# A change to a kernel

A Trainium2 kernel in Tile. Each change is traced through the code before it is run; then its result is given, and at the end why.

## The inputs

From the reference program:

~~~python
kernel_name = 'mk_conv_attn_hybrid_d2_conv_nhwc256_362c03'
~~~

The reference program's inputs, by name, type and shape:

~~~text
x: float32 [1, 64, 64, 256]
L0_conv_W1: float32 [256, 256, 1, 1]
L0_conv_W3: float32 [256, 256, 3, 3]
L0_conv_W5: float32 [256, 256, 5, 5]
L0_conv_Wdw: float32 [768, 1, 3, 3]
L0_conv_Wproj: float32 [256, 256, 1, 1]
L0_conv_temperature: float32 [8, 1, 1]
L1_attn_in_proj_w: float32 [2, 1024, 256]
L1_attn_conv_w: float32 [2, 512, 4]
L1_attn_conv_b: float32 [2, 512]
L1_attn_x_proj_w: float32 [2, 48, 512]
L1_attn_dt_proj_w: float32 [2, 512, 16]
L1_attn_dt_proj_b: float32 [2, 512]
L1_attn_A_log: float32 [2, 512, 16]
L1_attn_Dp: float32 [2, 512]
L1_attn_out_proj_w: float32 [2, 256, 512]
L1_attn_ln_g: float32 [256]
L1_attn_ln_b: float32 [256]
L1_attn_w1: float32 [512, 256]
L1_attn_b1: float32 [512]
L1_attn_w2: float32 [256, 512]
L1_attn_b2: float32 [256]
L1_ffn_Wr: float32 [256, 8]
L1_ffn_br: float32 [8]
L1_ffn_W1: float32 [8, 256, 512]
L1_ffn_b1: float32 [8, 512]
L1_ffn_W2: float32 [8, 512, 256]
L1_ffn_b2: float32 [8, 256]
L1_ffn_gamma: float32 [256]
L1_ffn_beta: float32 [256]
~~~

## The kernel

This version passes the check below. Parts that the changes do not touch are left out, as marked.

~~~python
from contextlib import ExitStack
import concourse.bass as bass
import concourse.tile as tile
from concourse import mybir
from concourse._compat import with_exitstack
from concourse.masks import make_identity
FP = mybir.dt.float32
BF = mybir.dt.bfloat16
I32 = mybir.dt.int32
U32 = mybir.dt.uint32
AF = mybir.ActivationFunctionType
ALU = mybir.AluOpType
# ... lines 13 to 15 left out
P = 128
# ... lines 17 to 19 left out
CT = C // P
N = 512
NCH = NT // N
NB = NT // P
ROWS = N // W
NE = 8
# ... lines 26 to 28 left out
ET = DI // P
DS = 16
# ... lines 31 to 47 left out
    for _ in range(n):
# ... lines 49 to 54 left out
class Ctx:
    def __init__(self, tc, pool, rows, small):
        nc = self.nc = tc.nc
        self.rows = rows
# ... lines 59 to 61 left out
        self.ident = pool.tile([P, P], FP, name="ident")
# ... lines 63 to 74 left out
def layer_norm(cx, pool, new_psum, src, dst, mul=None, rest=0, centred=False, halves=False):
    nc = cx.nc
    xc = src
    def summed(x):
        if halves:
            both = pool.tile([P, N], FP, name="ln_both", tag="ln_rstd", bufs=1)
            nc.vector.tensor_tensor(both, x[:, 0, :], x[:, 1, :], ALU.add)
            yield "PE"
        ps = new_psum()
        if halves:
            nc.tensor.matmul(ps, cx.mean_mat, both, start=True, stop=True)
        else:
            for t in range(CT):
                nc.tensor.matmul(ps, cx.mean_mat, x[:, t, :], start=t == 0, stop=t == CT - 1)
        return ps
    if not centred:
        ps = yield from summed(src)
        yield "DVE"
        xc = pool.tile([P, CT, N], FP, name="ln_xc", tag="ln_xc", bufs=1)
        nc.vector.tensor_tensor(xc, src, ps[:, None, :].to_broadcast([P, CT, N]), ALU.subtract)
    yield "ACT"
    nc.scalar.activation(dst, xc, AF.Square)
    yield "PE"
    ps = yield from summed(dst)
    yield "ACT"
    rstd = pool.tile([P, N], FP, name="ln_rstd", tag="ln_rstd", bufs=1)
    nc.scalar.activation(rstd[0:1, :], ps[0:1, :], AF.Identity, bias=cx.eps[0:1, :])
    row = cx.rows.tile([1, N], FP, name="ln_row", tag="ln_row", bufs=2)
    nc.sync.dma_start(out=row, in_=rstd[0:1, :])
    few = pool.tile([P, N // P], FP, name="ln_few", tag="ln_few", bufs=1)
    nc.sync.dma_start(out=few, in_=row.rearrange("o (p j) -> (o p) j", p=P))
    for at in range(1 + rest):
        yield "POOL" if at == rest else "DMA"
    nc.gpsimd.tensor_tensor(few, few, cx.minus_half, ALU.pow)
    inv = cx.rows.tile([1, N], FP, name="ln_inv", tag="ln_inv", bufs=2)
    nc.sync.dma_start(out=inv.rearrange("o (p j) -> (o p) j", p=P), in_=few)
    nc.sync.dma_start(out=rstd, in_=inv.to_broadcast([P, N]))
    for at in range(1 + rest):
        yield "POOL" if at == rest else "DMA"
    (mul or nc.vector).tensor_tensor(dst, xc, rstd[:, None, :].to_broadcast([P, CT, N]), ALU.mult)
    yield "ACT"
def deviations(cx, few, ps, sq, cols=range(N // P)):
    nc, at = cx.nc, slice(cols[0], cols[-1] + 1)
# ... lines 118 to 124 left out
def spread(cx, ps, diag, few, cols=range(N // P)):
# ... lines 126 to 129 left out
    at = slice(P * cols[0], P * cols[-1] + P)
    cx.nc.tensor.matmul(ps[:, at], cx.mean_mat, diag[:, at], start=True, stop=True)
def conv_phase(cx, xT, w1, w3, w5, temp, qd, kd, vd, uk, uv):
    nc, tc = cx.nc, cx.tc
    HR = 32
    LAG = 24
    TX = W // 4
    with ExitStack() as ctx:
        one = ctx.enter_context(tc.tile_pool(name="a_one", bufs=1))
# ... lines 139 to 143 left out
        pms = ctx.enter_context(tc.tile_pool(name="a_pms", bufs=1, space=PSUM))
# ... lines 145 to 192 left out
            y = tp.tile([P, 4, 32], FP, name="py", tag="t")
            nc.vector.tensor_tensor(y, x, first_of[:, None, :].to_broadcast([P, 4, 32]), ALU.mult)
            ps = pms.tile([P, N], FP, name="ps", tag=f"ps{t}")
# ... lines 196 to 215 left out
        def weights(kind, co, dy, r):
# ... lines 217 to 233 left out
            for i in (3, 5) if kind == "v" else (3,):
                o, store = pair(i)
                w_ = w if i == 3 else w[::-1]
                if kind == "k":
                    madd(x, w_[2], 4.0, w_[0])
                    odd = w_[1]
                else:
# ... lines 241 to 243 left out
                    odd = y
# ... lines 245 to 335 left out
        at = {"load": 0, "job": 0, "used": 0}
# ... lines 337 to 410 left out
        def sides(pad, r0):
            rows = slice(0 if r0 > 1 else r0, r0 + HR)
# ... lines 413 to 472 left out
            ps = pms.tile([P, N], FP, name="ps", tag="ps0")
# ... lines 474 to 478 left out
        def norm_inverse(chunks, ps):
# ... lines 480 to 485 left out
            for j, (_, kind, t, _) in enumerate(chunks):
                back.append(pms.tile([P, N], FP, name="ps", tag=f"ps{j}"))
# ... lines 488 to 519 left out
        with tc.manual_schedule(engines=ORDERED):
# ... lines 521 to 534 left out
            ps = pms.tile([P, N], FP, name="ps", tag="ps0")
# ... lines 536 to 542 left out
            ps = pms.tile([P, N], FP, name="ps", tag="ps1")
# ... lines 544 to 567 left out
            first = inputs("k", 0)
# ... lines 569 to 651 left out
class Early:
    def __init__(self, cx, pool, w_in, w_x, w_dt):
        nc = self.nc = cx.nc
        self.cx, self.pool = cx, pool
# ... lines 656 to 669 left out
    def wide(self, nm):
        return self.pool.tile([P, ET, N + 3], FP, name=nm, tag="wide")
    def stage(self, ud, pair):
        nc, cx = self.nc, self.cx
# ... lines 674 to 710 left out
def attention_phase(cx, early, xT, wproj, qd, kd, vd, x1d, ud):
    nc, tc = cx.nc, cx.tc
    with ExitStack() as ctx:
        one = ctx.enter_context(tc.tile_pool(name="b_one", bufs=1))
        qp = ctx.enter_context(tc.tile_pool(name="b_q", bufs=2))
        ep = ctx.enter_context(tc.tile_pool(name="b_e", bufs=10))
        sp = ctx.enter_context(tc.tile_pool(name="b_s", bufs=4))
        sm = ctx.enter_context(tc.tile_pool(name="b_sm", bufs=1))
        wp = ctx.enter_context(tc.tile_pool(name="b_w", bufs=4))
        op = ctx.enter_context(tc.tile_pool(name="b_o", bufs=2))
        tl = ctx.enter_context(tc.tile_pool(name="b_tl", bufs=1))
# ... lines 722 to 734 left out
        now, held = [0], [False]
# ... lines 736 to 745 left out
        def project(c, oT):
# ... lines 747 to 749 left out
            x1 = tl.tile([P, CT, N], FP, name="x1", tag="x1")
# ... lines 751 to 766 left out
        def add(xs, ys, out=None, first=False):
            out = out or [(wp if first else sp).tile([P, 2, N], FP, name="s", tag="s") for _ in xs]
            for x, y, z in zip(xs, ys, out):
                nc.vector.tensor_tensor(z, x, y, ALU.add)
            return out
# ... lines 772 to 781 left out
        def gather(g, kb, ss):
# ... lines 783 to 786 left out
            else:
                for x, y in zip(g.sums[0], ss):
                    nc.gpsimd.dma_start(out=x, in_=y, accum_op=ALU.add)
        def sum_up(g):
            g.den = bank("den", 1)
            for h in range(4):
                for ss in g.sums:
                    nc.tensor.matmul(
                        g.den[32 * h : 32 * h + 32, :], ones, ss[h // 2][:, h % 2, :],
                        start=ss is g.sums[0], stop=ss is g.sums[-1],
# ... lines 797 to 801 left out
            else:
                turning.append(turn(g, rs))
        def turn(g, rs):
            nc.scalar.copy(rs, g.den)
            rows = cx.rows.tile([4, N], FP, name="den_rows", tag="den_rows", bufs=2)
            for h in range(4):
                nc.sync.dma_start(out=rows[h : h + 1, :], in_=rs[32 * h : 32 * h + 1, :])
            yield
            few = sm.tile([P, 4 * N // P], FP, name="den_few", tag="den_few")
            nc.sync.dma_start(out=few, in_=rows.rearrange("h (p j) -> (h p) j", j=4 * N // P))
            yield
            nc.vector.reciprocal(few, few)
            back = cx.rows.tile([4, N], FP, name="den_back", tag="den_back", bufs=2)
            nc.sync.dma_start(out=back.rearrange("h (p j) -> (h p) j", j=4 * N // P), in_=few)
# ... lines 816 to 818 left out
        def divide(g, rs):
            nc.vector.tensor_tensor(g.oT[:, g.t, :], g.o, rs, ALU.mult)
            if g.t == CT - 1 and not g.last:
                queue.append(project(g.c, g.oT))
# ... lines 823 to 825 left out
        early.load()
        load_kv(1)
        nc.sync.dma_start(out=wpj, in_=wproj)
        for c in range(NCH):
# ... lines 830 to 833 left out
            for t in range(CT):
                g, sums = Group(c, t, oT), None
                for kb in range(NB):
# ... lines 837 to 844 left out
                    for i in range(2):
                        e = ep.tile([P, 2, N], FP, name="e", tag="e")
                        nc.scalar.activation(e, ps[i], AF.Exp)
                        es.append(e)
# ... lines 849 to 856 left out
                    if kb % 8 == 1:
                        sums = add(last[2], es, None, kb == 1)
                    elif kb % 8:
                        add(sums, es, sums)
                    if kb % 8 == 7:
                        gather(g, kb, sums)
# ... lines 863 to 865 left out
                    if turning and kb in (7, 9, 11, 18) and not step(turning[0]):
                        turning.pop(0)
                    if (c, t, kb) == (NCH - 2, 1, 12):
                        queue.append(early.stage(ud, pair))
                    if queue and (held[0] or kb % 2 and 6 < kb < 30):
                        held[0] = False
                        if not step(queue[0]):
                            queue.pop(0)
# ... lines 874 to 877 left out
def general_attention_phase(cx, xT, wproj, over, qs, qd, kd, vd, md, x1d, ud):
    nc, tc = cx.nc, cx.tc
    with tc.tile_pool(name="g_q", bufs=2) as pool:
# ... lines 881 to 885 left out
    with ExitStack() as ctx:
        one = ctx.enter_context(tc.tile_pool(name="g_one", bufs=1))
        kbp = ctx.enter_context(tc.tile_pool(name="g_kb", bufs=1))
        ep = ctx.enter_context(tc.tile_pool(name="g_e", bufs=4))
        sm = ctx.enter_context(tc.tile_pool(name="g_sm", bufs=2))
        tl = ctx.enter_context(tc.tile_pool(name="g_tl", bufs=1))
        psc = ctx.enter_context(tc.tile_pool(name="g_psc", bufs=2, space=PSUM))
        pav = ctx.enter_context(tc.tile_pool(name="g_pav", bufs=2, space=PSUM))
        pmx = ctx.enter_context(tc.tile_pool(name="g_pmx", bufs=1, space=PSUM))
# ... lines 895 to 912 left out
        def rows(p, h):
            r = 64 * (p % 2) + 32 * h
            return slice(r, r + 32)
        def load_pair(p):
            i = p % 2
            for h in range(2):
                nc.sync.dma_start(out=kz[i][64 * h : 64 * h + 32, :], in_=kd[p // 2][rows(p, h), :])
# ... lines 920 to 922 left out
        def maxima(p):
# ... lines 924 to 927 left out
            def load_q(c):
                for h in range(2):
                    nc.gpsimd.dma_start(
                        out=qb[c % 3][64 * h : 64 * h + 32, h, :], in_=qd[p // 2][rows(p, h), N * c : N * c + N]
# ... lines 932 to 949 left out
            nc.tensor.transpose(ps[0:64, 0, 0:P], nmx.rearrange("p h b -> p (h b)"), cx.ident)
# ... lines 951 to 954 left out
        def project(c):
            xr = tl.tile([P, CT, N], FP, name="xr", tag="xr")
# ... lines 957 to 966 left out
            x1 = tl.tile([P, CT, N], FP, name="x1", tag="x1")
            nc.vector.tensor_tensor(x1, xr, ps, ALU.add)
            nc.sync.dma_start(out=x1d[c], in_=x1)
            yield
            u = tl.tile([P, CT, N], FP, name="u", tag="u")
            yield from layer_norm(cx, tl, lambda: pmx.tile([P, 2, N], FP, name="mx", tag="mx")[:, 0, :], x1, u)
            nc.sync.dma_start(out=ud[c], in_=u)
            yield
        def load_qx(p, c):
            q_t = qx[c % 3]
            for h in range(2):
                nc.sync.dma_start(
                    out=q_t[64 * h : 64 * h + 32, h, :], in_=qd[p // 2][rows(p, h), N * c : N * c + N]
# ... lines 980 to 986 left out
        for p in range(4):
# ... lines 988 to 991 left out
            for c in range(NCH):
# ... lines 993 to 1017 left out
                for h in range(2):
                    nc.vector.reciprocal(rs[64 * h : 64 * h + 32, :], av[64 * h + 32 : 64 * h + 64, :])
                    nc.vector.tensor_tensor(
                        oT[rows(p, h), p // 2, N * c : N * c + N],
# ... lines 1022 to 1027 left out
def mamba_phase(cx, early, w_in, w_x, w_out, w1, w2, x1d, ud, bcd, dtd, x2d, u2d, usum):
    nc, tc = cx.nc, cx.tc
    with ExitStack() as ctx:
        one = ctx.enter_context(tc.tile_pool(name="c_one", bufs=1))
        pr = ctx.enter_context(tc.tile_pool(name="c_pr", bufs=2))
        sp = ctx.enter_context(tc.tile_pool(name="c_sp", bufs=1))
        bcp = ctx.enter_context(tc.tile_pool(name="c_bc", bufs=5))
        dtp = ctx.enter_context(tc.tile_pool(name="c_dt", bufs=3))
        up = ctx.enter_context(tc.tile_pool(name="c_u", bufs=3))
        hp = ctx.enter_context(tc.tile_pool(name="c_h", bufs=4))
        ip = ctx.enter_context(tc.tile_pool(name="c_i", bufs=2))
        tl = ctx.enter_context(tc.tile_pool(name="c_tl", bufs=1))
        pda = ctx.enter_context(tc.tile_pool(name="c_pda", bufs=2, space=PSUM))
        py = ctx.enter_context(tc.tile_pool(name="c_py", bufs=1, space=PSUM))
# ... lines 1042 to 1046 left out
        odd = one.tile([P, 2], FP, name="odd")
        nc.vector.tensor_reduce(odd, cx.ident.rearrange("p (a b) -> p b a", b=2), AX.X, ALU.add)
        nc.vector.tensor_scalar(odd[:, 1:2], odd[:, 1:2], 1e33, None, ALU.mult)
        nc.vector.memset(odd[:, 0:1], 0.0)
        for d in range(2):
            for lst, have, src, shape, nm in (
                (win, early.win, w_in, [P, CT, 2 * DI], "win"), (wx, early.wx, w_x, [P, ET, DR + 2 * DS], "wx"),
                (wout, None, w_out, [P, ET, C], "wout"),
            ):
                if d == 0 and have is not None:
                    lst.append(have)
                    continue
                t_ = one.tile(shape, FP, name=f"{nm}{d}")
                nc.sync.dma_start(out=t_, in_=src[d])
                lst.append(t_)
            aneg.append(one.tile([P, ET * DS], FP, name=f"aneg{d}"))
            halo.append(halos[:, d])
            st = one.tile([P, DI // 32, SQ], FP, name=f"state{d}")
            nc.vector.memset(st, 0.0)
            state.append(st)
            if d == 0:
                taps.append(early.taps)
                continue
            tp = one.tile([P, ET * 4, P], FP, name=f"taps{d}")
            diagonals(cx, tp, d)
            taps.append(tp)
        wdt = early.wdt
# ... lines 1074 to 1078 left out
        for d in range(2):
            for e in range(ET):
                nc.vector.tensor_scalar(
                    skip[d][:, e, :].rearrange("q (j p) -> q j p", j=4), cx.ident.rearrange("q (p j) -> q j p", j=4),
# ... lines 1083 to 1088 left out
        def mm_psum():
            return pmm.tile([P, N], FP, name="mm", tag="mm")
        def tl_psum():
            return ptl.tile([P, N], FP, name="tl", tag="tl")
        def in_proj(d, u, e):
            ps = mm_psum()
            for t in range(CT):
                nc.tensor.matmul(
                    ps, win[d][:, t, P * e : P * e + P], u[:, t, ::-1] if d else u[:, t, :],
                    start=t == 0, stop=t == CT - 1,
                )
            return ps
        def load_u(i):
            c, d = divmod(i, 2)
            u = early.new_u()
            nc.sync.dma_start(out=u, in_=ud[NCH - 1 - c if d else c])
            gots[i] = {"u": u}
        def in_pair(q, e):
            return [in_proj(q % 2, gots[q]["u"], e), in_proj(q % 2, gots[q]["u"], e + 1)]
        def few():
            return sp.tile([P, N], FP, name="few", tag="few", bufs=3)
        def prepare(q):
            d, got = q % 2, gots[q]
            ps = in_pair(q, 0)
            yield
            yield
            xp = early.wide("xp")
            nc.scalar.copy(xp[:, :, 0:3], halo[d])
            for v in range(2):
                nc.scalar.copy(xp[:, v, 3:], ps[v])
            ps = in_pair(q, 2)
            yield
            yield
            for v in range(2):
                nc.scalar.copy(xp[:, 2 + v, 3:], ps[v])
            nc.scalar.copy(halo[d], xp[:, :, N : N + 3])
            for _ in range(4):
                yield
            xc = None
            for e in range(ET + 1):
                if e > 0:
                    xc = got["xc"] = xc or pr.tile([P, ET, N], FP, name="xc", tag="xc")
                    nc.scalar.activation(xc[:, e - 1, :], ps, AF.Identity, bias=cx.col(f"convb{d}", e - 1))
                if e < ET:
                    ps = mm_psum()
                    for k in range(4):
                        nc.tensor.matmul(
                            ps, taps[d][:, 4 * e + k, :], xp[:, e, k : k + N], start=k == 0, stop=k == 3
                        )
                yield
            nc.scalar.activation(xc, xc, AF.Silu)
            exp_and_log()
            yield
            ps = mm_psum()
# ... lines 1143 to 1160 stand in the diff
                    ps = mm_psum()
                    nc.tensor.matmul(ps, wdt[r, P * e : P * e + P], xd[r, :], start=True, stop=True)
# ... lines 1163 to 1211 stand in the diff
                eng.tensor_tensor(dt[:, e, 0:1], dt[:, e, 0:1], odd[:, 1:2], ALU.add)
                for w, piece in enumerate((dt[:, e, :], x)):
                    nc.sync.dma_start(out=dtd[2 * q + w][e].rearrange("p j n -> (p j) n"), in_=piece)
        def load_first(q, h):
            t_ = got_first[q, h] = ip.tile([P, 4, 2], FP, name="first_r", tag="first_r", bufs=1)
            rows = first_rows.pop((q, h)).rearrange("(c j) e -> c (j e)", j=4)
            nc.sync.dma_start(out=t_.rearrange("p j e -> p (j e)"), in_=rows[:, None].to_broadcast([32, 4, 8]))
        def carry(q, h, part):
            tiles = slice(2 * h, 2 * h + 2)
            if part == 0:
                x = brought[q, h] = ip.tile([P, 2, 2, SQ], FP, name="brought", tag="in")
                first = got_first.pop((q, h)).rearrange("p (a b) e -> p e a b", b=2)[:, :, :, 1]
                a = aneg[q % 2].rearrange("p (e a b k) -> p e a b k", e=ET, a=2, b=2)[:, tiles, :, 1, :]
                nc.gpsimd.tensor_tensor(x, a, first[..., None].to_broadcast([P, 2, 2, SQ]), ALU.mult)
            elif part == 1:
                nc.scalar.activation(brought[q, h], brought[q, h], AF.Exp)
            else:
                old = state[q % 2].rearrange("p (e a b) k -> p e a b k", a=2, b=2)[:, tiles, :, 1, :]
                nc.gpsimd.tensor_tensor(brought[q, h], brought[q, h], old, ALU.mult)
        def load_bc(i, k):
            tiles = []
            for nm, r in (("b", 0), ("c", DS)):
                t_ = bcp.tile([P, N], FP, name=nm, tag=nm)
                rows = bcd[i][r : r + DS, :].rearrange("(s k) n -> k s n", s=4)[k]
                nc.sync.dma_start(out=t_, in_=rows[None].to_broadcast([32, 4, N]))
                tiles.append(t_)
            bcs[i, k] = tiles
        def load_dt(i, e, j):
            tiles = []
            for v, nm in enumerate(("dtr", "dtxr")):
                t_ = dtp.tile([P, 2, N], FP, name=nm, tag=nm)
                rows = dtd[2 * i + v][e, :, j : j + 2, :].rearrange("p j n -> p (j n)")
                nc.sync.dma_start(
                    out=t_.rearrange("p j n -> p (j n)"), in_=rows[:, None].to_broadcast([32, 4, 2 * N])
                )
                tiles.append(t_)
            dts[i, e, j] = tiles
        def output(i):
            c, d = divmod(i, 2)
            g = gots[i]["xc"]
            if d == 0:
                m_of[c] = tl.tile([P, CT, N], FP, name="m", tag="m", bufs=2)
            for co in range(CT):
                ps = mm_psum()
                for f in range(ET):
                    nc.tensor.matmul(
                        ps, wout[d][:, f, P * co : P * co + P], g[:, f, :], start=f == 0, stop=f == ET - 1
                    )
                yield
                if d == 0:
                    nc.scalar.copy(m_of[c][:, co, :], ps)
                else:
                    nc.vector.tensor_tensor(m_of[c][:, co, :], m_of[c][:, co, :], ps, ALU.add)
            yield
# ... lines 1266 to 1281 stand in the diff
            ]
            for f in range(FT):
                ps = tl_psum()
                for t in range(CT):
                    nc.tensor.matmul(ps, w1s[:, t, P * f : P * f + P], hn[:, t, :], start=t == 0, stop=t == CT - 1)
                yield "ACT"
                a = a1[f // 2][:, f % 2, :]
                nc.scalar.activation(a, ps, AF.Identity, scale=0.01, bias=b1c[:, f : f + 1])
                yield "PE"
                nc.vector.scalar_tensor_tensor(a, ps, cx.col("b1", f), a, ALU.add, ALU.max)
            x2 = m
            for co in range(CT):
                ps = tl_psum()
# ... lines 1295 to 1298 left out
                yield "DMA"
                yield "PE"
# ... lines 1301 to 1304 left out
            u2 = tl.tile([P, CT, N], FP, name="u2", tag="hn")
            yield from layer_norm(cx, tl, tl_psum, x2, u2, nc.gpsimd, 2)
            nc.sync.dma_start(out=u2d[c], in_=u2)
            nc.vector.tensor_reduce(usum[:, :, c : c + 1], u2, AX.X, ALU.add)
            yield "DMA"
        def start():
            got, xp = gots[0], early.xp
            x1 = tl.tile([P, CT, N], FP, name="x1", tag="a1b")
            nc.gpsimd.dma_start(out=x1, in_=x1d[NCH - 1])
            un = tl.tile([P, CT, N], FP, name="un", tag="hn")
            norm = layer_norm(cx, tl, tl_psum, x1, un, nc.gpsimd)
            gots[1] = {"u": un}
            nc.scalar.copy(halo[0], xp[:, :, N : N + 3])
            xc = got["xc"] = pr.tile([P, ET, N], FP, name="xc", tag="xc")
# ... lines 1319 to 1324 left out
            pd = mm_psum()
            for e in range(ET):
                nc.tensor.matmul(pd[0:nx, :], wx[0][:, e, :], xc[:, e, :], start=e == 0, stop=e == ET - 1)
            xd = few()[0:nx, :]
            nc.scalar.copy(xd, pd[0:nx, :])
            nc.sync.dma_start(out=bcd[0], in_=xd[DR:nx, :])
            load_bc(0, 0)
            ex = early.wide("ex")[:, :, 0:N]
            dt = got["dt"] = sp.tile([P, ET, N], FP, name="dt", tag="dt")
            def soft(e):
                ps = mm_psum()
                nc.tensor.matmul(ps, wdt[0:DR, P * e : P * e + P], xd[0:DR, :], start=True, stop=True)
                nc.scalar.activation(ex[:, e, :], ps, AF.Abs, bias=cx.col("dtb0", e))
                nc.vector.tensor_scalar(dt[:, e, :], ps, cx.col("dtb0", e), 0.0, ALU.add, ALU.max)
                nc.scalar.activation(ex[:, e, :], ex[:, e, :], AF.Exp, scale=-1.0)
            def rest(e):
                rd = few()
                nc.vector.tensor_scalar(rd, ex[:, e, :], -1.0, -1.0, ALU.mult, ALU.add)
                nc.vector.scalar_tensor_tensor(rd, rd, 1.0, ex[:, e, :], ALU.add, ALU.add)
                nc.vector.tensor_tensor(dt[:, e, :], dt[:, e, :], rd, ALU.add)
            def log(e):
                nc.scalar.activation(ex[:, e, :], ex[:, e, :], AF.Ln, bias=1.0)
# ... lines 1347 to 1349 left out
            for v in range(2):
                dt_piece(0, v, 0, ex, nc.vector)
# ... lines 1352 to 1369 left out
            zs = in_pair(0, ET)
# ... lines 1371 to 1376 left out
            for h in range(2):
                z = sp.tile([P, 2, N], FP, name="z", tag="z", bufs=3)
                got.setdefault("z", []).append(z)
                for f in range(2):
                    nc.scalar.copy(z[:, f, :], zs[f])
                if h == 0:
                    zs = in_pair(0, ET + 2)
                    for v in range(2):
                        dt_piece(0, v, 1, ex)
# ... lines 1386 to 1390 left out
            dt_piece(0, 0, 2, ex)
            yield
            dt_piece(0, 1, 2)
            yield
            for z in got["z"]:
                nc.scalar.activation(z, z, AF.Silu)
            exp_and_log()
            dt_piece(0, 0, 3, ex)
            yield
            dt_piece(0, 1, 3)
            yield
        def ahead():
            wc = win[0][:, 0, :].rearrange("p (f c) -> p f c", f=ET)
            near, far = win[0][:, 1, 0:P], win[0][:, 1, P : 2 * P]
            m, g = m_of[NCH - 1], gots[2 * NCH - 1]["xc"]
            x1 = early.wide("x1")[:, 0:CT, 0:N]
            nc.sync.dma_start(out=x1, in_=x1d[NCH - 1])
            less, b1p = slab(ET), slab(FT)
            for f in range(ET):
                nc.scalar.activation(
                    wc[:, f, :], wout[1][:, f, :], AF.Identity, scale=-1.0 / C, accum_out=less[:, f : f + 1]
                )
                yield
            for f in range(ET):
                nc.scalar.activation(wc[:, f, :], wout[1][:, f, :], AF.Identity, bias=less[:, f : f + 1])
                yield
            nc.scalar.activation(far, cx.mean_mat, AF.Identity, scale=-1.0)
            nc.gpsimd.tensor_tensor(near, cx.ident, far, ALU.add)
            ps = mm_psum()
# ... lines 1420 to 1429 left out
            end.update(wc=wc, x1=x1, b1p=b1p, centred=[mm_psum() for _ in range(CT)])
# ... lines 1431 to 1440 left out
            end["sum"] = [tl_psum(), None]
# ... lines 1442 to 1447 left out
        def plain(co, *parts):
            for v in parts:
                if v == "x":
                    a, b = cx.ident, end["x1"][:, co, :]
                elif v == "m":
                    a, b = cx.ident, m_of[NCH - 1][:, co, :]
                else:
                    a, b = wout[1][:, v, P * co : P * co + P], gots[2 * NCH - 1]["xc"][:, v, :]
                nc.tensor.matmul(end["sum"][co], a, b, start=v == "x", stop=False)
        def ending():
# ... lines 1458 to 1460 left out
            end["sum"][1] = pda.tile([P, 2, N], FP, name="wide", tag="da")[:, 0, :]
# ... lines 1462 to 1464 left out
            g = gots[2 * NCH - 1]["xc"]
# ... lines 1466 to 1470 left out
            sq = early.new_u()
# ... lines 1472 to 1475 left out
            few = tl.tile([P, N // P], FP, name="ln_few", tag="ln_few")
            deviations(cx, few, mm_psum(), sq)
            plain(1, 2, 3)
            plain(0, 3)
            rs = mm_psum()
            spread(cx, rs, bcp.tile([P, N], FP, name="diag", tag="b"), few)
            hn = dtp.tile([P, CT, N], FP, name="hn_end", tag="dtxr")
            for t in range(CT):
                nc.vector.scalar_tensor_tensor(
                    hn[:, t, :], xc[:, t, :], cx.col("lng", t), rs, ALU.mult, ALU.mult
# ... lines 1486 to 1490 left out
            halves = [tl.tile([P, 2, N], FP, name="a1a", tag=tag) for tag in ("ln_xc", "a1b")]
            def up_proj(f):
                pv[f] = mm_psum() if f < 2 else pair[:, f - 2, :]
                for t in range(CT):
                    nc.tensor.matmul(
                        pv[f], w1s[:, t, P * f : P * f + P], hn[:, t, :], start=t == 0, stop=t == CT - 1
                    )
            def leaky(f):
                a = halves[f // 2][:, f % 2, :]
                nc.scalar.activation(a, pv[f], AF.Identity, scale=0.01, bias=b1c[:, f : f + 1])
# ... lines 1501 to 1522 left out
            nc.scalar.activation(m[:, 0, :], end["sum"][0], AF.Identity, bias=cx.col("b2", 0))
            nc.vector.tensor_scalar(m[:, 1, :], end["sum"][1], cx.col("b2", 1), None, ALU.add)
            nc.sync.dma_start(out=x2d[c], in_=m)
            pm = mm_psum()
# ... lines 1527 to 1529 left out
            u2 = tl.tile([P, CT, N], FP, name="u2", tag="hn")
# ... lines 1531 to 1533 left out
            pz, pl = ptl.tile([P, N], FP, name="tl", tag="tl"), mm_psum()[:, 0:NE]
# ... lines 1535 to 1543 left out
            few2 = tl.tile([P, N // P], FP, name="ln_few", tag="ln_few")
            deviations(cx, few2, mm_psum(), u2)
# ... lines 1546 to 1549 left out
            nc.scalar.activation(z.rearrange("p j e -> p (j e)"), pz[:, 0 : NE * N // P], AF.Identity, scale=1.0 / NT)
# ... lines 1551 to 1555 left out
            rs = mm_psum()
            spread(cx, rs, bcp.tile([P, N], FP, name="diag", tag="b"), few2)
            for t in range(CT):
                nc.vector.tensor_tensor(u2[:, t, :], x2c[:, t, :], rs, ALU.mult)
            nc.scalar.dma_start(out=u2d[c], in_=u2)
        end, used, slab_of = {}, [2 * P], [win[0][:, 1, :]]
        def slab(n):
            used[0] += n
            return slab_of[0][:, used[0] - n : used[0]]
        slots = [
# ... lines 1566 to 1572 stand in the diff
                return
            i, e, k, j = slots[n]
            da = das[n] = pda.tile([P, 2, N], FP, name="da", tag="da")
            for v in range(2):
                a = SQ * (4 * e + j + v) + k
                nc.scalar.activation(
                    da[:, v, :], dts[i, e, j][0][:, v, :], AF.Exp, scale=aneg[i % 2][:, a : a + 1]
                )
        def inflow(n):
            if n >= len(slots):
                return
            i, e, k, j = slots[n]
            u = us[n] = up.tile([P, 2, N], FP, name="dbx", tag="dbx")
# ... lines 1586 to 1590 left out
        def recur(n):
            i, e, k, j = slots[n]
            da, u = das[n], us.pop(n)
            h = hs[n] = hp.tile([P, 2, N], FP, name="h", tag="h")
            if n % SPS in POOLED:
# ... lines 1596 to 1600 left out
            if n % SPS not in POOLED:
# ... lines 1602 to 1605 left out
        def bring(n, pool=False):
# ... lines 1607 to 1612 left out
            x, old = us[n][:, 1, 0:1], brought[i, e // 2][:, e % 2, j // 2, k : k + 1]
            if pool:
                nc.gpsimd.tensor_tensor(x, x, old, ALU.add)
            else:
                nc.scalar.activation(x, x, AF.Identity, bias=old)
        def keep(n):
            i, e, k, j = slots[n]
            g = 4 * e + j
            nc.scalar.copy(state[i % 2][:, g : g + 2, k], das.pop(n)[:, :, N - 1])
        def sum_states(n, js=range(4)):
            i, e, k, _ = slots[n]
            if k == 0:
                ys[i, e] = py.tile([P, N], FP, name="y", tag="y")
                nc.tensor.matmul(ys[i, e], skip[i % 2][:, e, :], gots[i]["xc"][:, e, :], start=True, stop=False)
            for j in js:
                nc.tensor.matmul(
                    ys[i, e][32 * j : 32 * j + 32, :], cx.sel, hs[n + j // 2][:, j % 2, :],
                    start=False, stop=k == SQ - 1,
                )
            if 3 in js:
                del hs[n], hs[n + 1]
        def close(i, e):
            g, z = gots[i]["xc"], gots[i]["z"]
# ... lines 1636 to 1649 stand in the diff
        needs = ["PE"]
        with tc.manual_schedule(engines=ORDERED):
            gots[0] = {"u": early.u}
            begin = start()
            step(begin)
            coming = prepare(1)
            tails, prep, out, last = [], None, None, None
            for n, (i, e, k, j) in enumerate(slots):
                at = n % SPS
                if at == 0:
# ... lines 1660 to 1677 left out
                if n > 0 and (n - 1) % SPS in POOLED:
                    pooled(n - 1)
                if j == 2 and n > 2 and (n - 3) % SPS in POOLED:
                    sum_states(n - 3)
                if j == 0 and n > 0:
                    if (n - 2) % SPS not in POOLED:
# ... lines 1684 to 1688 left out
                if 1 <= at <= 3 and out is not None:
                    step(out)
                    if at == 3:
                        out = None
                        if (i - 1) % 2:
                            tails.append(tail((i - 1) // 2))
                if at == 0 and i > 0:
                    for z in gots[i]["z"]:
                        nc.scalar.activation(z, z, AF.Silu)
                    exp_and_log()
                if i == 0:
                    step(begin)
                step(prep, LATE.get(at, 1) if i == 0 else 1)
# ... lines 1702 to 1709 stand in the diff
                    carry(i + (at > 16), at < 16, 1)
# ... lines 1711 to 1717 stand in the diff
                            tails.pop(0)
                            needs[0] = "PE"
            ending()
def router(cx, slab, logits_ps):
    nc = cx.nc
    logits, nmax, ex, tot = slab(NE), slab(1), slab(NE), slab(1)
    nc.vector.tensor_tensor(logits, logits_ps, cx.col("br", 0, NE), ALU.add)
    nc.vector.tensor_reduce(nmax, logits, AX.X, ALU.max, negate=True)
    nc.scalar.activation(ex, logits, AF.Exp, bias=nmax)
    nc.vector.tensor_reduce(tot, ex, AX.X, ALU.add)
    nc.vector.reciprocal(tot, tot)
    rw = slab(NE)
    nc.vector.tensor_scalar(rw, ex, tot, CAPACITY / NT, ALU.mult, ALU.min)
# ... lines 1731 to 1738 left out
    nc.scalar.activation(ex2, top, AF.Exp, bias=nmax2)
# ... lines 1740 to 1743 left out
    nc.scalar.activation(tw[:, 1:2], near, AF.Exp, scale=tot2)
# ... lines 1745 to 1749 left out
def expert_phase(cx, experts, x2d, u2d, outT):
    nc, tc = cx.nc, cx.tc
    with ExitStack() as ctx:
        one = ctx.enter_context(tc.tile_pool(name="d_one", bufs=1))
        io = ctx.enter_context(tc.tile_pool(name="d_io", bufs=3))
        hp = ctx.enter_context(tc.tile_pool(name="d_h", bufs=2))
        tl = ctx.enter_context(tc.tile_pool(name="d_tl", bufs=2))
        pmm = ctx.enter_context(tc.tile_pool(name="d_pmm", bufs=4, space=PSUM))
        po = ctx.enter_context(tc.tile_pool(name="d_po", bufs=2, space=PSUM))
        pln = ctx.enter_context(tc.tile_pool(name="d_pln", bufs=2, space=PSUM))
# ... lines 1760 to 1775 left out
        for k in range(2):
# ... lines 1777 to 1789 left out
            w2s.append(w2k)
        ps = pln.tile([P, N], FP, name="ln", tag="ln")
# ... lines 1792 to 1794 left out
        def finish(c, r, x):
            o = io.tile([P, CT, N], FP, name="o", tag="o")
            yield from layer_norm(
                cx, tl, lambda: pln.tile([P, N], FP, name="ln", tag="ln"), r, o, centred=True, halves=True
# ... lines 1799 to 1813 left out
        def last_chunk(u, x, h):
            c, both = NCH - 1, (range(0, N // P // 2), range(N // P // 2, N // P))
            r = tl.tile([P, CT, N], FP, name="r", tag="r")
            sq = io.tile([P, CT, N], FP, name="sq", tag="u")
            o = io.tile([P, CT, N], FP, name="o", tag="o")
            few = tl.tile([P, N // P], FP, name="ln_few", tag="ln_few", bufs=1)
            diag = tl.tile([P, N], FP, name="diag", tag="ln_rstd", bufs=1)
            stat = [pln.tile([P, N], FP, name="ln", tag="ln") for _ in range(2)]
            for t in range(CT):
                nc.scalar.activation(x[:, t, :], x[:, t, :], AF.Identity, bias=cx.col("beta", t))
# ... lines 1824 to 1845 left out
            deviations(cx, few, stat[0], sq, both[0])
            part(both[1], 1)
            spread(cx, stat[1], diag, few, both[0])
            deviations(cx, few, stat[0], sq, both[1])
            write(both[0])
            spread(cx, stat[1], diag, few, both[1])
            write(both[1])
        behind = None
        with tc.manual_schedule(engines=ORDERED):
            for c in range(NCH):
                u, h = u_next, hp.tile([P, 2, FT, N], FP, name="h", tag="h")
                for k in range(2):
                    for f in range(FT):
# ... lines 1859 to 1863 left out
                        nc.scalar.activation(h[:, k, f, :], ps, AF.Gelu, bias=b1s[k][:, f : f + 1])
# ... lines 1865 to 1874 left out
                r = tl.tile([P, CT, N], FP, name="r", tag="r")
# ... lines 1876 to 1886 left out
):
# ... lines 1888 to 1890 left out
    cx = Ctx(tc, const, dram, small)
    cx.gmat_in = gmat
    usum = const.tile([P, CT, NCH - 1], FP, name="usum")
    cx.tw = const.tile([P, 2], FP, name="tw")
    cx.which = const.tile([P, NE], U32, name="which")
    cx.rows_of = const.tile([P, 2, 2], U32, name="rows_of")
    lane = const.tile([P, 2], I32, name="lane")
    nc.gpsimd.iota(lane, [[1, 2]], base=0, channel_multiplier=2)
    cx.lanes = const.tile([P, 2], FP, name="lanes")
# ... lines 1900 to 1933 left out
    with tc.tile_pool(name="early", bufs=1) as pool:
        early = Early(cx, pool, w_in, w_x, w_dt)
        attention_phase(cx, early, xT, wproj, qd, kd, vd, x1d, ud)
        mamba_phase(cx, early, w_in, w_x, w_out, w_m1, w_m2, x1d, ud, bcd, dtd, x2d, u2d, usum)
    expert_phase(cx, experts, x2d, u2d, outT)
    with tc.If(nc.values_load(beyond[0:1, 0:1]) > 0):
        general_attention_phase(cx, xT, wproj, over, qd, qg, kd, vd, md, x1g, ug)
        with tc.tile_pool(name="early", bufs=1) as pool:
            early = Early(cx, pool, w_in, w_x, w_dt)
            early.load()
            with tc.tile_pool(name="g_psx", bufs=2, space=PSUM) as psx:
                drain(early.stage(ug, lambda: psx.tile([P, 2, N], FP, name="sx", tag="sx")))
            mamba_phase(cx, early, w_in, w_x, w_out, w_m1, w_m2, x1g, ug, bcg, dtg, x2g, u2g, usum)
        expert_phase(cx, experts, x2g, u2g, outT)
def _layout(i):
# ... lines 1949 to 1980 left out
    small = np.concatenate([fields[n] for n, _ in _FIELDS], axis=1)
# ... lines 1982 to 2004 left out
def kernel(**inputs):
    import numpy as np
    import concourse.bacc as bacc
    from concourse.bass_utils import run_bass_kernel_spmd
# ... lines 2009 to 2019 left out
~~~

## The check

Each version is built for the chip and then run in the instruction-level simulator with its race detector on. The run must end, and the outputs must be finite and agree with the reference within bounds. A version can fail by a data race, a semaphore race, a deadlock, NaN or inf, wrong values, a read of memory that it has not written, or a refusal by the build. The simulator fills memory that was never written with NaN and refuses most reads of bytes that still belong to an earlier tile. Tile gives a tile its slot at its first write; tiles of one tag take their slots in the order in which the code first writes them, while other ready work may be reordered; a deadlock over slots is found when the kernel is built.

## Change 1, to the kernel above

~~~diff
--- before.py
+++ after.py
@@ -1143,18 +1143,23 @@
             nx = DR + 2 * DS
             for e in range(ET):
                 nc.tensor.matmul(ps[0:nx, :], wx[d][:, e, :], xc[:, e, :], start=e == 0, stop=e == ET - 1)
+            z_of(q, 0)
             yield
             xd = few()[0:nx, :]
             nc.scalar.copy(xd, ps[0:nx, :])
+            keep_z(q, 0)
+            z_of(q, 1)
             at = 0 if d else DR
             nc.sync.dma_start(out=bcd[q], in_=xd[at : at + 2 * DS, :])
             yield
             r = slice(32 * d, 32 * d + DR)
             ex = dt = None
             for e in range(ET + 1):
+                if e == 0:
+                    keep_z(q, 1)
                 if e > 0:
                     ex = early.wide("ex")[:, :, 0:N] if e == 1 else ex
-                    dt = dt or sp.tile([P, ET, N], FP, name="dt", tag="dt")
+                    dt = got["dt"] = dt or sp.tile([P, ET, N], FP, name="dt", tag="dt")
                     nc.scalar.activation(ex[:, e - 1, :], ps, AF.Abs, bias=cx.col(f"dtb{d}", e - 1))
                     nc.scalar.activation(dt[:, e - 1, :], ps, AF.Relu, bias=cx.col(f"dtb{d}", e - 1))
                 if e < ET:
@@ -1163,49 +1168,68 @@
                 yield
             nc.scalar.activation(ex, ex, AF.Exp, scale=-1.0)
             yield
+            ln = early.wide("ln")[:, :, 0:N]
             rds, sums = {}, {}
-            for e in range(ET + 2):
-                if e < ET:
-                    rd = rds[e] = few()
-                    nc.scalar.activation(rd, ex[:, e, :], AF.Identity, scale=-1.0, bias=-1.0)
-                    nc.scalar.add(rd, rd, 1.0)
+            def logs(e):
+                nc.scalar.activation(ln[:, e, :], ex[:, e, :], AF.Ln, bias=1.0)
+            def rounding(e):
+                rds[e] = few()
+                nc.scalar.activation(rds[e], ex[:, e, :], AF.Identity, scale=-1.0, bias=-1.0)
+                nc.scalar.add(rds[e], rds[e], 1.0)
+            def total(e):
+                ps = sums[e] = mm_psum()
+                for v, x in enumerate((rds.pop(e), ex[:, e, :], dt[:, e, :], ln[:, e, :])):
+                    nc.tensor.matmul(ps, cx.ident, x, start=v == 0, stop=v == 3)
+            def keep_dt(e):
+                ps = sums.pop(e)
+                nc.scalar.copy(dt[:, e, :], ps)
+                if q < 2:
+                    return
+                h = e // 2
+                if e % 2 == 0:
+                    firsts[q, h] = ip.tile([P, 2], FP, name="first", tag="first")
+                nc.scalar.copy(firsts[q, h][:, e % 2 : e % 2 + 1], ps[:, 0:1])
+                if e % 2:
+                    first_rows[q, h] = cx.rows.tile([P, 2], FP, name="first_row", tag="first_row", bufs=2)
+                    nc.sync.dma_start(out=first_rows[q, h], in_=firsts[q, h])
+            rounding(0)
+            yield
+            logs(0)
+            yield
+            for e in range(ET):
+                total(e)
+                if e < ET - 1:
+                    rounding(e + 1)
+                if 0 < e < 3:
+                    keep_z(q, e + 1)
                 if e > 1:
-                    nc.scalar.copy(dt[:, e - 2, :], sums.pop(e - 2))
-                if 0 < e <= ET:
-                    ps = sums[e - 1] = mm_psum()
-                    for v, x in enumerate((rds.pop(e - 1), ex[:, e - 1, :], dt[:, e - 1, :])):
-                        nc.tensor.matmul(ps, cx.ident, x, start=v == 0, stop=v == 2)
+                    dt_piece(q, 1, e - 2)
                 yield
-            nc.scalar.activation(ex, ex, AF.Ln, bias=1.0)
-            zs = in_pair(q, ET)
-            yield
-            got["dt"] = dt
-            for at, (v, e) in enumerate(((0, 0), (1, 0), (0, 1), (0, 2), (0, 3), (1, 1))):
-                if at == 3 and q > 1:
-                    load_first(q, 0)
-                dt_piece(q, v, e, ex)
-                if at in (0, 2):
-                    z = sp.tile([P, 2, N], FP, name="z", tag="z", bufs=3)
-                    got.setdefault("z", []).append(z)
-                if at < 4:
-                    nc.scalar.copy(z[:, at % 2, :], zs[at % 2])
-                if at == 1:
-                    zs = in_pair(q, ET + 2)
-                    if q + 1 < 2 * NCH:
-                        load_u(q + 1)
+                keep_dt(e)
+                if e < ET - 1:
+                    logs(e + 1)
+                if e < 2:
+                    z_of(q, e + 2)
+                if e == 1 and q + 1 < 2 * NCH:
+                    load_u(q + 1)
                 yield
+            dt_piece(q, 1, 2)
+            if q > 1:
+                load_first(q, 0)
+            yield
+            yield
+            dt_piece(q, 1, 3)
+            yield
+        def z_of(q, e):
+            zs[e] = in_proj(q % 2, gots[q]["u"], ET + e)
+        def keep_z(q, e):
+            if e % 2 == 0:
+                gots[q].setdefault("z", []).append(sp.tile([P, 2, N], FP, name="z", tag="z", bufs=3))
+            nc.scalar.copy(gots[q]["z"][e // 2][:, e % 2, :], zs.pop(e))
         def dt_piece(q, v, e, ex=None, eng=nc.gpsimd):
             dt, xc = gots[q]["dt"], gots[q]["xc"]
             if v == 0:
                 eng.tensor_tensor(dt[:, e, :], dt[:, e, :], ex[:, e, :], ALU.add)
-                if q < 2:
-                    return
-                if e == 0:
-                    firsts[q] = ip.tile([P, ET], FP, name="first", tag="first", bufs=1)
-                nc.gpsimd.tensor_tensor(firsts[q][:, e : e + 1], dt[:, e, 0:1], odd[:, 0:1], ALU.add)
-                if e % 2:
-                    first_rows[q, e // 2] = cx.rows.tile([P, 2], FP, name="first_row", tag="first_row", bufs=2)
-                    nc.sync.dma_start(out=first_rows[q, e // 2], in_=firsts[q][:, e - 1 : e + 1])
             else:
                 x = few()
                 eng.tensor_tensor(x, dt[:, e, :], xc[:, e, :], ALU.mult)
@@ -1266,16 +1290,25 @@
         def tail(c):
             m = m_of[c]
             hn = tl.tile([P, CT, N], FP, name="hn", tag="hn")
-            yield from layer_norm(cx, tl, tl_psum, m, hn, nc.gpsimd, 2)
-            x1 = tl.tile([P, CT, N], FP, name="x1", tag="ln_xc")
+            x1 = tl.tile([P, CT, N], FP, name="x1", tag="a1b")
             nc.sync.dma_start(out=x1, in_=x1d[c])
+            waits = 0
+            for need in layer_norm(cx, tl, tl_psum, m, hn, nc.gpsimd, 2):
+                waits += need == "DMA"
+                if need != "DMA" or waits > 3:
+                    yield need
+                    continue
+                yield "PE" if waits < 3 else "ACT"
+                if waits > 1:
+                    nc.scalar.copy(m[:, waits - 2, :], ps)
+                if waits < 3:
+                    ps = tl_psum()
+                    nc.tensor.matmul(ps, cx.ident, m[:, waits - 1, :], start=True, stop=False)
+                    nc.tensor.matmul(ps, cx.ident, x1[:, waits - 1, :], start=False, stop=True)
             for t in range(CT):
                 nc.scalar.activation(
                     hn[:, t, :], hn[:, t, :], AF.Identity, scale=cx.col("lng", t), bias=cx.col("lnb", t)
                 )
-            yield "DMA"
-            yield "POOL"
-            nc.gpsimd.tensor_tensor(m, x1, m, ALU.add)
             yield "PE"
             a1 = [
                 tl.tile([P, 2, N], FP, name="a1a", tag="ln_xc"), tl.tile([P, 2, N], FP, name="a1b", tag="a1b"),
@@ -1566,7 +1599,7 @@
             (i, e, k, j) for i in range(2 * NCH) for e in range(ET) for k in range(SQ) for j in (0, 2)
         ]
         SPS = ET * SQ * 2
-        firsts, first_rows, got_first, brought = {}, {}, {}, {}
+        zs, firsts, first_rows, got_first, brought = {}, {}, {}, {}, {}
         gots, bcs, dts, m_of, das, us, ys, hs = {}, {}, {}, {}, {}, {}, {}, {}
         def decay(n):
             if n >= len(slots):
@@ -1636,14 +1669,14 @@
             nc.vector.tensor_tensor(g[:, e, :], ys.pop((i, e)), z[e // 2][:, e % 2, :], ALU.mult)
         there = set()
         CARRY = {30: (0, 0), 31: (0, 2), 9: (1, 0), 11: (1, 2)}
-        POOLED = {4, 10, 12, 18, 28}
+        POOLED = {0, 4, 8, 12, 16, 20, 28}
         AHEAD = 5
         LATE = {0: 0, 1: 0, 2: 0, 3: 0, 5: 2, 6: 2, 7: 5, 15: 2, 16: 2, 17: 2}
         LONG = {1, 9, 17, 24}
         FULL = {
-            "PE": {0, 1, 2, 3, 4, 5, 6, 7, 9, 18, 19, 20, 21, 23, 24, 25, 27, 29},
-            "ACT": {0, 6, 7, 8, 9, 16, 17, 18, 19, 20, 21, 22, 23, 30, 31},
-            "POOL": {0, 1, 2, 4, 24, 25, 26, 27, 28, 29, 30, 31},
+            "PE": {0, 1, 2, 3, 4, 5, 6, 7, 9, 10, 19, 20, 21, 22, 23, 25, 27, 29},
+            "ACT": {0, 6, 7, 8, 9, 12, 13, 14, 15, 16, 20, 21, 22, 23, 29, 30, 31},
+            "POOL": {0, 1, 2, 4, 5, 8, 9, 12, 13, 16, 17, 20, 21, 23, 25, 26, 28, 29, 30, 31},
             "DVE": {8, 11, 16, 24},
             "DMA": {},
         }
@@ -1702,8 +1735,6 @@
                 if at >= SPS - AHEAD and i + 2 < 2 * NCH:
                     coming = coming or prepare(i + 2)
                     step(coming)
-                if i > 0 and at in (2, 4):
-                    dt_piece(i, 1, 2 if at == 2 else 3)
                 if at == 1 and i > 1:
                     load_first(i, 1)
                 elif at in (10, 30) and 1 < i + (at > 16) < 2 * NCH:
@@ -1711,7 +1742,7 @@
                 if i == 2 * NCH - 1 and at in (4, 5, 6, 7, 10, 11, 12, 13, 15, 17, 19, 21, 23, 25, 27, 28, 29, 30):
                     last = last or ahead()
                     step(last)
-                for _ in range(1 + (i == 2 * NCH - 1 and at in (4, 6, 7))):
+                for _ in range(1 + 0):
                     if tails and (i == 2 * NCH - 1 or at not in FULL[needs[0]]):
                         needs[0] = next(tails[0], None)
                         if needs[0] is None:
~~~

### Trace

**1. The diff, hunk by hunk.**
- `@@ 1143`: `z_of` and `keep_z` calls are woven in (PSUM tag "mm", SBUF tag "z"). `got["dt"]` is set earlier.
- `@@ 1163`: adds `ln = early.wide("ln")[:, :, 0:N]`, a third user of tag "wide" in `prepare`. Adds `logs`, `rounding`, `total` and `keep_dt`. The sum now takes four matmuls. `firsts` becomes `[P, 2]` tiles in pool `c_i`. Several calls of `dt_piece(q, 1, …)` move in.
- `@@ 1266`: `tail` loads `x1` in tag "a1b", and adds it to `m` by identity matmuls and ACT copies.
- `@@ 1566`: adds `zs`.
- `@@ 1636`: changes `POOLED` and `FULL`.
- `@@ 1702`, `@@ 1711`: remove two `dt_piece` calls and the extra tail steps.

**2. z pieces.** Is every `zs` key written before its pop? `z_of(q,0)` precedes `keep_z(q,0)`, then `z_of(q,1)` precedes `keep_z(q,1)` at `e == 0`. In the loop, trip e=0 issues `z_of(q,2)` and trip 1 issues `z_of(q,3)`. `keep_z(q,2)` runs in trip 1 and `keep_z(q,3)` in trip 2. Each pop follows its write. A "z" tile is created at e=0 and e=2, two per chunk as before. Reading PSUM on ACT into SBUF is legal. No fault here.

**3. How many slots has "wide"?** The method is printed whole: `return self.pool.tile([P, ET, N + 3], FP, name=nm, tag="wide")`, with no `bufs` argument. `self.cx, self.pool = cx, pool` takes the constructor's pool, and both callers open it with `tc.tile_pool(name="early", bufs=1)`. All tiles of one tag share `bufs` slots, so "wide" has exactly one.

The previous code fits one slot. `xp` is last read by the conv matmuls (`xp[:, e, k : k + N]`, final trip e=3). `ex` is first written by the Abs at e=1 of the later loop. From there to the end of the old `prepare` only `ex` was live, and `nc.scalar.activation(ex, ex, AF.Ln, bias=1.0)` worked in place.

**4. Lifetimes of `ex` and `ln` in the new code, q=1.** `ex` gets the slot at its Abs write, once `xp` is released. Then follow `activation(ex, ex, AF.Exp, scale=-1.0)` and `ln = early.wide("ln")`. The call alone takes no slot.
- `rounding(0)` reads `ex[:, 0, :]`; yield.
- `logs(0)`: `nc.scalar.activation(ln[:, 0, :], ex[:, 0, :], AF.Ln, bias=1.0)`. This is the first write of `ln`, and it reads `ex`.
- Trip 0: `total(0)` reads `ex[:, 0, :]` and `ln[:, 0, :]`, `rounding(1)` reads `ex[:, 1, :]`, and `logs(1)` reads it again.
- Trip 1: `total(1)` reads `ex[:, 1, :]`, `rounding(2)` and `logs(2)` read `ex[:, 2, :]`.
- Trip 3: `total(3)` reads `ex[:, 3, :]` and `ln[:, 3, :]`; this is the last use of `ex`.

Can `ln` get the slot at `logs(0)`? The only slot belongs to `ex`, whose release depends on all its accessors. One accessor is `logs(0)` itself, and `total(0)` to `total(3)` come later. `logs(0)` needs the slot, the slot needs `ex` released, and the release needs `logs(0)` done. The cycle closes on a single instruction.

**5. Could anything loosen that cycle?** Reordering cannot help, because the waiting instruction is itself an accessor of the tile it waits for. Taking the slice `[:, :, 0:N]` gives a view of the whole tile, not a separate slot. The omitted lines 656 to 669 follow the assignment of `self.pool`, and the diff touches neither `wide` nor the pool's `bufs=1`. `prepare(1)` certainly runs: `coming = prepare(1)` is stepped through at i=0. So the allocation cannot be satisfied on any schedule.

**6. Dt sums.** `keep_dt(e)` pops what `total(e)` put in the same trip, and `rds.pop(e)` finds `rounding(e)` from two steps before. The "few" tag has 3 slots: `rds[e]`, `rds[e+1]` and the `x` of `dt_piece`. The pieces come out as e=0 in trip 2, e=1 in trip 3, then 2 and 3 after the loop, each after its `keep_dt`. `firsts` reads `ps[:, 0:1]`, before `dt_piece` adds `odd` to `dt[:, e, 0:1]`, so the true first column is kept. Numerically, relu + rounding + ex + ln equals what the three-term sum plus the later `ex` add gave.

**7. Step budget.** Does `prepare` still end in time? Old yields: 14 up to Silu, 2, 5, 1, then 6, 1 and 6, making 35. New: 14, 2, 5, 1, then 2, 8, 2 and 1, also 35. That needs 36 steps. From q=2, `AHEAD` gives 5 and the next 32 slots give 32, so 37. For q=1, `LATE` gives 32 − 4 + 9 = 37. The budget holds.

**8. Tail.** `rest=2` yields "DMA" twice before each "POOL", four in all. At waits=1 the first `ps` is filled; at 2 `m[:, 0, :]` is copied and a second `ps` filled; at 3 `m[:, 1, :]` is copied; the fourth passes through. Layer norm's final multiply reads `ln_xc`, not `m`, so overwriting `m` then is harmless. `x1` in "a1b" has its last read in the matmul at waits=2, before the `a1` tile named "a1b" is written. The depth of `ptl` is left out.

**9. `POOLED`.** All entries are even, so j=0. `sum_states(n - 3)` runs at the odd slot three later: slot 0 at 3, slot 28 at 31. Slot 0 has k=0 and opens `y` at n=3, before slot 2 is summed at n=4. Nothing wrong shows; `pooled` itself is left out.

**10. Weighing.** Steps 2 and 6 to 9 show no fault in the printed lines. Steps 3 to 5 show one that is certain: `logs(0)` reads `ex` while its output `ln` needs the single "wide" slot that `ex` holds. The forecast is a slot deadlock found at build, before any value is computed.

Verdict before the run: it deadlocks (chance of passing: 4 in 100).

### Result

The version deadlocked.

~~~text
DeadlockException: Deadlock detected!
Tile dtr_12154 (needed by I-12155, InstDMACopy from kernel.py::1268) is waiting for a slot of tag 'dtr' (without tag= or offset=, a tile's tag is its name) of pool 'c_dt' (bufs=3); all of that tag's slots are held by dtr_11968, dtr_12009, dtr_12110.
Tile ln_12087 (needed by I-12100, InstActivation from kernel.py::1174) is waiting for a slot of tag 'wide' of pool 'early' (bufs=1); all of that tag's slots are held by ex_12047.
Tile dbx_12145 (needed by I-12146, InstTensorTensor from kernel.py::1619) is waiting for a slot of tag 'dbx' (without tag= or offset=, a tile's tag is its name) of pool 'c_u' (bufs=3); all of that tag's slots are held by dbx_12091, dbx_12101, dbx_12128.
If the tiles on a line above must be live at the same time, raise bufs= for their tag or give some of them another tag.
  line 2047, in kernel: with tile.TileContext(nc) as tc:
~~~

## Trying a fix

Steps 3 to 5 found it: I-12100 is `logs`, `ln_12087` waits for the only "wide" slot, and `ex_12047` holds it; the dtr and dbx lines likely follow. A repair must keep `ex[:, e, :]` for its matmul; logging in place afterwards needs no second tile.

~~~diff
--- before.py
+++ after.py
@@ -1169,8 +1169,7 @@
             nc.scalar.activation(ex, ex, AF.Exp, scale=-1.0)
             yield
-            ln = early.wide("ln")[:, :, 0:N]
             rds, sums = {}, {}
             def logs(e):
-                nc.scalar.activation(ln[:, e, :], ex[:, e, :], AF.Ln, bias=1.0)
+                nc.scalar.activation(ex[:, e, :], ex[:, e, :], AF.Ln, bias=1.0)
             def rounding(e):
                 rds[e] = few()
@@ -1179,6 +1178,8 @@
             def total(e):
                 ps = sums[e] = mm_psum()
-                for v, x in enumerate((rds.pop(e), ex[:, e, :], dt[:, e, :], ln[:, e, :])):
-                    nc.tensor.matmul(ps, cx.ident, x, start=v == 0, stop=v == 3)
+                for v, x in enumerate((rds.pop(e), ex[:, e, :], dt[:, e, :])):
+                    nc.tensor.matmul(ps, cx.ident, x, start=v == 0, stop=False)
+                logs(e)
+                nc.tensor.matmul(ps, cx.ident, ex[:, e, :], start=False, stop=True)
             def keep_dt(e):
                 ps = sums.pop(e)
@@ -1195,18 +1196,15 @@
             rounding(0)
             yield
-            logs(0)
             yield
             for e in range(ET):
+                if 0 < e < 3:
+                    keep_z(q, e + 1)
                 total(e)
                 if e < ET - 1:
                     rounding(e + 1)
-                if 0 < e < 3:
-                    keep_z(q, e + 1)
                 if e > 1:
                     dt_piece(q, 1, e - 2)
                 yield
                 keep_dt(e)
-                if e < ET - 1:
-                    logs(e + 1)
                 if e < 2:
                     z_of(q, e + 2)
~~~

No `ln` tile remains, so "wide" goes from `xp` to `ex` and back. The `ex` matmul precedes the in-place log, and the log precedes the last matmul. ACT now waits on PE inside `total`; `keep_z` therefore comes first, so that its PSUM slot is freed before that wait. The yields are unchanged. The left-out `pooled` and the new `POOLED` set may still hide a second fault, but a pass is likely. Chance of passing: 82 in 100.

The patched version deadlocked.

~~~text
DeadlockException: Deadlock detected!
Tile dtr_19101 (needed by I-19102, InstDMACopy from kernel.py::1266) is waiting for a slot of tag 'dtr' (without tag= or offset=, a tile's tag is its name) of pool 'c_dt' (bufs=3); all of that tag's slots are held by dtr_18888, dtr_18937, dtr_19055.
Tile mm_19066 (needed by I-19067, InstMatmult from kernel.py::1135) is waiting for a slot of tag 'mm' (without tag= or offset=, a tile's tag is its name) of pool 'c_pmm' (bufs=2); all of that tag's slots are held by mm_19021, mm_19040.
Tile m_19020 (needed by I-19039, InstTensorCopy from kernel.py::1284) is waiting for a slot of tag 'm' (without tag= or offset=, a tile's tag is its name) of pool 'c_tl' (bufs=2); all of that tag's slots are held by m_16335, m_17691.
[cut]
~~~

### A second try, on top of the first

The first fault is gone: no tile of tag "wide" waits in the printed lines. Another, which it hid, now shows, in a message that is cut. `m_19020` needs the third "m" slot, and both are held. `output` writes a new `m` every 64 slots, and `tail` reads its `m` until the second `layer_norm` subtracts. With the new `FULL`, one step per slot and likely no yields in the left-out lines, a tail takes about 74 slots. Recounted, `tail(3)` subtracts at slot 27 of i=11, while `output(10)` needs its slot at 2. The stuck copy then likely strands the two mm tiles. A repair must let the tails catch up; two steps while another tail queues, and in the last chunk, keep the new tables. The line `range(1 + 0)` allows none.

~~~diff
--- before.py
+++ after.py
@@ -1741,5 +1741,5 @@
                     last = last or ahead()
                     step(last)
-                for _ in range(1 + 0):
+                for _ in range(1 + (i == 2 * NCH - 1 or len(tails) > 1)):
                     if tails and (i == 2 * NCH - 1 or at not in FULL[needs[0]]):
                         needs[0] = next(tails[0], None)
~~~

A recount with two steps while a tail queues settles: each tail subtracts at about slot 14 of the chunk before its `m` slot is needed, and the lag stops growing. In the last chunk the tail leaves `tl_psum` before `ahead` likely takes it. Steps keep their order inside a tail, so its tiles rotate as before. Left-out lines around `pooled` and the cut message remain the risk, yet a pass is likely. Chance of passing: 80 in 100.

The patched version passed the check.

The run confirms that both waits are gone in the check; nothing ran on a chip. The patch cures both faults. It gives up computing the logarithm a step ahead and the single tail step per slot; thinning `FULL` could have served instead. "about 74 slots" is wrong: the first three tails recount to 82, 88 and 72. "about slot 14" is wrong too: with the second patch the first tail subtracts at slot 31 of i=3, and the later ones whose `m` slot is needed again at slot 9 of the chunk before. Yields and `ahead` in left-out lines were guessed. The `keep_z` move is unproven alone.

## Why change 1 failed

Two rules decide the case, both from the check's statement and the messages: tiles of one tag share its slots, and a slot is given at the first write. An instruction cannot wait for a slot whose holder it still reads itself; the in-place `Ln` protected "wide" before.

The second fault is one of pace. Tag "m" has two slots, so a tail must have taken its last read of `m` before `output` writes the second `m` after it. The last read is the subtraction in the second `layer_norm`. Otherwise the copy waits for a tail step that the code places later. Tails run one after another, so when they average more than 64 slots the lag grows from one to the next. The new `FULL` raises the blocked slots from 12 to 20 for "POOL" and from 15 to 17 for "ACT". The new `tail` counts too: three of its yields of "DMA", which blocks no slot, become "PE", "PE" and "ACT". With no yields assumed in the left-out lines, the former table and tail settle at 64 slots. The new tail with the former table takes 87 and then 82, and its third subtracts too late, so restoring `FULL` alone would not have kept pace.

On a chip. The build stops while the instructions are being ordered, so no program exists and nothing reaches a chip.

The trace in hindsight. The forecast was right, and by the real cause: steps 3 to 5 decided it. They did not foresee the `dtr` and `dbx` lines, which the first message lists but does not link to the cycle.

The trace missed the second fault. Step 10 is too wide where it says that steps 2 and 6 to 9 show no fault in the printed lines. Step 1 names the change of `FULL`, but no step counts the tail's steps against it. Step 7 does such a count for `prepare` alone, and its 35 yields hold on a recount. Step 8 follows the tail's data and PSUM tiles correctly, but does not ask when `m` is released. The same kind of count, made for `tail` against the two "m" slots, shows the lag passing from one tail to the next.

Steps 8 and 9 left the depth of `ptl` and the body of `pooled` open. The patched version passed with the new `POOLED` set and the new loading and summing of `x1` in `tail`, so neither of these needed a repair in the check.

To carry over. When a change replaces an in-place operation by one into a new tile of an existing tag, count the tag's slots against the tiles live at the new tile's first write; with bufs=1, an instruction that reads the old tile to write the new one can never start. When a change alters the slots in which a background generator may step, or what its steps wait for, count that generator's steps per period against the slots of every tile that it holds: a small lag grows until a later tile finds none.
